# A change to a kernel

A Trainium2 kernel in raw Bass. Each change is traced through the code before it is run; then its result is given, and at the end why.

## The inputs

From the reference program:

~~~python
kernel_name = 'mk_gnn_preln_d4_gnn_r8_78c9fd'
~~~

The reference program's inputs, by name, type and shape:

~~~text
x: float32 [6250, 64]
src: int32 [206250]
dst: int32 [206250]
edge_type_16: int32 [206250]
edge_type_32: int32 [206250]
edge_weight: float32 [206250]
L1_gnn_beta: float32 [2]
L2_gnn_weight: float32 [16, 64, 64]
L3_gnn_basis: float32 [30, 64, 64]
L3_gnn_coeff: float32 [32, 30]
L3_gnn_self_weight: float32 [64, 64]
L3_gnn_bias: float32 [64]
~~~

## The kernel

This version passes the check below. Parts that the changes do not touch are left out, as marked.

~~~python
import concourse.bass as bass
from concourse import mybir
from contextlib import ExitStack
F32 = mybir.dt.float32
BF16 = mybir.dt.bfloat16
I32 = mybir.dt.int32
ALU = mybir.AluOpType
ACT = mybir.ActivationFunctionType
AX = mybir.AxisListType.X
P = 128
# ... lines 11 to 20 stand in the diff
RANGE = 40.0
class Plan:
    def __init__(self, nodes, edges, rel_a, rel_b, bases):
        self.nodes, self.edges = nodes, edges
        self.rel_a, self.rel_b, self.bases = rel_a, rel_b, bases
        self.blocks = -(-nodes // P)
        self.last = nodes - (self.blocks - 1) * P
        self.lanes, self.cols = P, -(-edges // P)
        self.full, self.rest = edges // self.cols, edges % self.cols
# ... lines 30 to 33 left out
            ends.append(min(ends[-1] + 12, self.stages))
        self.ends = sorted(set(ends))
# ... lines 36 to 46 stand in the diff
        self.rnd, self.slot = rnd, slot
        self.two, self.three, self.six = slot % 2, slot % 3, slot % PIPE
        self.g = rnd * ring + slot
def gnn_program(nc, x, src, dst, type_a, type_b, weight, beta, w_a, basis, coeff, w_self, bias, out):
    pl = Plan(x.shape[0], src.shape[0], w_a.shape[0], coeff.shape[0], basis.shape[0])
    NB, LANES, COLS, NI, NG = pl.blocks, pl.lanes, pl.cols, pl.items, pl.groups
    CH = pl.stage
    FULL = NB - 1 if pl.last < P else NB
    def scratch(name, shape, dt=F32):
# ... lines 56 to 61 left out
    ctx = ExitStack()
    with ctx:
        def sb(name, shape, dt=F32):
            return ctx.enter_context(nc.sbuf_tensor(name, shape, dt))
# ... lines 66 to 75 stand in the diff
        def zcol(k, dt=F32):
            return Z[0:LANES, k * COLS:(k + 1) * COLS].bitcast(dt) if dt != F32 else Z[0:LANES, k * COLS:(k + 1) * COLS]
# ... lines 78 to 84 left out
        typ_b = weights[0:LANES, 0:COLS].bitcast(I32)
        o = COLS + 2 * PC * P
# ... lines 87 to 92 stand in the diff
        basis_sb = pd[0:pl.bases, 0:D * D].bitcast(F32)
        relw_sb = pd[0:pl.rel_b, D * D:2 * D * D].bitcast(F32)
        o = 0
        x_sb = Z[:, o:o + NB * D].rearrange("p (b f) -> p b f", f=D)
# ... lines 97 to 102 left out
        sq = Z[:, o:o + NB * D].rearrange("p (b f) -> p b f", f=D)
        o += NB * ROW
        rows = Z[:, o:o + RING * ITEMS * ROW].rearrange("p (s j f) -> p s j f", s=RING, j=ITEMS)
        o += RING * ITEMS * ROW
# ... lines 107 to 119 stand in the diff
        ident = sb("ident", [P, P])
# ... lines 121 to 138 stand in the diff
        guard = sb("guard", [P, 1])
        node_no = sb("node_no", [P, 2])
# ... lines 141 to 147 stand in the diff
        pen_t = sb("pen_t", [P, 3, ITEMS * P], BF16)
        score = sb("score", [P, 3, ITEMS])
# ... lines 150 to 159 stand in the diff
        out_sum = sb("out_sum", [P, NB])
        col_a = sb("col_a", [P, NB])
        col_b = sb("col_b", [P, NB])
        col_c = sb("col_c", [P, NB])
# ... lines 164 to 176 stand in the diff
        iota_made, consts_made = sem("iota_made"), sem("consts_made")
        relw_made, relw_kept, relw_stored = sem("relw_made"), sem("relw_kept"), sem("relw_stored")
        pads_made, pads_stored = sem("pads_made"), sem("pads_stored")
        counted, offsets_made, first_made, first_col_made = sem("counted"), sem("offsets_made"), sem("first_made"), sem("first_col_made")
        first_col_kept, reached_made, block_made = sem("first_col_kept"), sem("reached_made"), sem("block_made")
        blocks_ready = sem("blocks_ready")
# ... lines 183 to 190 left out
        high_made, piece_made, piece_used, out_summed = sem("high_made"), sem("piece_made"), sem("piece_used"), sem("out_summed")
# ... lines 192 to 195 left out
        dve_asks_act, act_answers = sem("dve_asks_act"), sem("act_answers")
# ... lines 197 to 203 stand in the diff
        chunk_made = [sem(f"chunk_made{k}") for k in range(4)]
        chunk_kept = [sem(f"chunk_kept{k}") for k in range(4)]
# ... lines 206 to 208 left out
        gathered = [sem(f"gathered{s}") for s in range(RING)]
# ... lines 210 to 216 stand in the diff
            return n + 1 + CREDIT
        EDGE, AGNN, PLAIN = "edge", "agnn", "plain"
        class Pass:
            def __init__(self, kind, every, gather, own, column=0, table=None):
                self.kind, self.column, self.table = kind, column, table
                self.every = every * NG
                self.gather = gather * NG
# ... lines 224 to 269 stand in the diff
        ON_DVE = [(), (1,)]
# ... lines 271 to 276 left out
        def copy_piece(eng, copy, k, at, c):
            slot = at.slot * PER[k] + c
# ... lines 279 to 285 stand in the diff
            for s in chunk_stored:
                sp.sem_inc(s, 1)
            for s in chunk_kept:
                sp.sem_inc(s, 2)
            whole = pl.full * COLS
# ... lines 291 to 297 stand in the diff
                sp.dma_start(wgt_c[pl.full:P, pl.rest:COLS], weight[0:COLS - pl.rest].unsqueeze(0)).then_inc(loaded_w, 16)
            sp.dma_start(basis_sb, basis.rearrange("b i o -> b (i o)")).then_inc(loaded_basis, 16)
            sp.dma_start(coeff_t[:, :], coeff.rearrange("r b -> b r"), allow_slow_non_contiguous=True).then_inc(loaded_basis, 16)
            sp.dma_start(bias_sb[:, :], bias.unsqueeze(0).to_broadcast([P, D])).then_inc(loaded_small, 16)
# ... lines 302 to 382 left out
        def _(act):
# ... lines 384 to 397 left out
            def work(ps_):
                e, own = ps_.every, ps_.own
# ... lines 400 to 405 left out
                def penalty(at):
                    nc.scalar.activation(pen_t[:, at.three, :], p_t[:, at.two, 0:ITEMS * P], ACT.Identity,
                                         bias=neg_big[:, 0:1], scale=BIG).then_inc(pen_made, 1)
                def exponentials(at):
                    act.wait_ge(shift_made, done(own + at.g))
                    act.wait_ge(msg_made, done(ps_.gather + at.g - 2))
# ... lines 412 to 419 stand in the diff
                    nc.scalar.copy(score_b[:, at.two, :], score[:, at.three, :]).then_inc(scored_b, 1)
                def hot_widened(at):
                    act.wait_ge(summed, done(e + at.g - 2))
                    nc.scalar.copy(hot_f[:, at.two, :, :], hot[:, at.six, :, :]).then_inc(hot_f_made, 1)
                steps = []
# ... lines 425 to 465 left out
            root(col_a[:, :])
            build(1)
# ... lines 468 to 474 stand in the diff
            def link(ins):
                steps[0] += 1
                ins.then_inc(dve_step, 1)
                dve.wait_ge(dve_step, steps[0])
# ... lines 479 to 491 left out
            v.engine_nop().then_inc(tails_made, 1)
            dve.wait_ge(iota_made, 2)
            v.tensor_scalar(ident[:, :], iota[:, 0:P], lane[:, 0:1], None, ALU.is_equal)
            v.tensor_scalar(ident_b[:, :], iota[:, 0:P], lane[:, 0:1], None, ALU.is_equal)
# ... lines 496 to 505 stand in the diff
            dve.wait_ge(extremes_turned, 1)
            link(v.reduce_max(spread_of[:, 0:2], p_max[0:1, 0:2 * P].rearrange("p (k l) -> p k l", k=2), AX))
# ... lines 508 to 562 left out
            with dve.Fori(0, NB) as b:
                v.tensor_scalar(hot_c, bin_c, iota[0:LANES, bass.ds(b, 1)], None, ALU.is_equal, ALU.add,
                                accum_out=lane_bin[0:LANES, bass.ds(b, 1)]).then_inc(dve_step, 1)
                dve.wait_ge(dve_step, linked(b, 1, 1))
# ... lines 567 to 587 stand in the diff
                cut = slice(start * 2 * CH, end * 2 * CH)
                with dve.Fori(0, NB) as b:
                    run_from = bin_from[0:LANES, bass.ds(b, 1)]
                    v.tensor_scalar(hot_c[:, cut], bin_c[:, cut], iota[0:LANES, bass.ds(b, 1)], None, ALU.is_equal).then_inc(dve_step, 1)
# ... lines 592 to 606 left out
                link(v.tensor_scalar(tmp_i[:, cut], tmp_i[:, cut], 7, None, ALU.arith_shift_right))
# ... lines 608 to 613 stand in the diff
            link(v.tensor_copy(low_c, tmp_i))
# ... lines 615 to 628 left out
            def bc(col, n=D):
                return col.unsqueeze(2).to_broadcast([P, NB, n])
# ... lines 631 to 640 left out
            def agnn_table(k):
# ... lines 642 to 648 left out
                for part in range(3):
                    link(v.tensor_copy(unit3[:, part, :, :], unit[:, :, :]))
                    if part < 2:
# ... lines 652 to 658 stand in the diff
                def items(a, at):
                    return a[:, bass.ds(at.g * ITEMS, ITEMS)]
# ... lines 661 to 668 stand in the diff
                                        nodes, ALU.is_equal).then_inc(hot_f_direct, 1)
                def multiply(at):
                    dve.wait_ge(gathered[at.slot], (ps_.gathers(at) + 1) * (16 * ITEMS))
                    dve.wait_ge(dst_rows, done(ps_.own + at.g))
                    v.tensor_tensor(prod[:, at.two, :, :], rows[:, at.slot, :, 0:D], p_row[:, at.two, :, :],
                                    ALU.mult).then_inc(multiplied, 1)
                def dot_products(at):
                    dve.wait_ge(multiplied, done(ps_.own + at.g))
                    v.reduce_sum(dot[:, at.two, :], prod[:, at.two, :, :], AX).then_inc(dotted, 1)
                def scores(at):
                    dve.wait_ge(dotted, done(ps_.own + at.g))
# ... lines 680 to 696 stand in the diff
                def messages(at):
                    if ps_.softmax:
                        dve.wait_ge(exp_made, done(own + at.g))
                        factor, mass = expd[:, at.two, :], expd[:, at.two, :]
                    else:
                        dve.wait_ge(gathered[at.slot], (ps_.gathers(at) + 1) * (16 * ITEMS))
                        dve.wait_ge(summed, done(e + at.g - 2))
                        factor, mass = items(pdf[:, :, 3], at), items(pdf[:, :, 2], at)
                    v.tensor_copy(msg[:, at.two, :, D], mass)
# ... lines 706 to 727 stand in the diff
                    four = h_parts[:, two, :].rearrange("p (q f) -> p q f", f=D)
# ... lines 729 to 754 left out
            ask(v.engine_nop())
# ... lines 756 to 768 stand in the diff
                agnn_table(k)
# ... lines 770 to 773 left out
                link(v.scalar_tensor_tensor(out=h_sb[:, :, :], in0=acc[:, :, 0:D], scalar=0.0, in1=bc(col_a[:, :]),
                                            op0=ALU.max, op1=ALU.mult))
# ... lines 776 to 794 stand in the diff
                pe.sem_inc(s, CREDIT)
            mm = nc.tensor.matmul
            pe.wait_ge(consts_made, 1)
            pe.wait_ge(extremes_made, 1)
            for k in range(2):
                last = mm(p_max[0:1, k * P:(k + 1) * P], extremes[:, k:k + 1], ident[:, :], start=True, stop=True)
# ... lines 801 to 803 left out
            is_wide = nc.values_load_multi_w_load_instructions(
                wide[0:1, 0:1], engines=[pe.engine], min_val=0, max_val=1,
                skip_runtime_bounds_check_because="the result of a comparison")[1][0]
# ... lines 807 to 822 left out
            mm(p_cnt[:, 64:64 + NB], ones[0:LANES, :], lane_bin[0:LANES, :], start=True, stop=True).then_inc(offsets_made, 1)
# ... lines 824 to 842 stand in the diff
                    pe.wait_ge(hot_made, done(own + at.g))
                    for j in range(ITEMS):
# ... lines 845 to 856 stand in the diff
                    mm(p_v[:, at.two, 0:ITEMS * P], ident_b[:, :], pen_t[:, at.three, :], start=True, stop=False)
                    for j in range(ITEMS):
                        last = mm(p_v[:, at.two, j * P:(j + 1) * P], score_b[:, at.two, j:j + 1].to_broadcast([P, P]),
                                  ident_b[:, :], start=False, stop=j == ITEMS - 1)
                    last.then_inc(spread, 1)
# ... lines 862 to 893 stand in the diff
                    pe.wait_ge(blk_split, done(k * NB + at.g))
                    for q in range(2):
                        last = nc.tensor.transpose(p_turn[:, at.slot, q * P:(q + 1) * P], h_parts[:, at.slot, q * P:(q + 1) * P], ident_b[:, :])
                    last.then_inc(blk_turned, 1)
                def product(to, at, col, n):
                    for part, q in enumerate((0, 0, 1)):
                        last = mm(to, ht[:, at.slot, q * P:(q + 1) * P], w_parts[:, part, col:col + n],
                                  start=part == 0, stop=part == 2)
                    return last
                def products(at):
                    pe.wait_ge(ht_kept, done(k * NB + at.g))
                    if k == 1:
                        pe.wait_ge(self_added, done(at.g - 1))
                        product(p_sum[:, 0:D], at, WCOLS - D, D).then_inc(self_made, 1)
                    for c in range(PER[k]):
# ... lines 909 to 914 stand in the diff
                pe.wait_ge(units_made, k + 1)
# ... lines 916 to 921 left out
def kernel(x, src, dst, edge_type_16, edge_type_32, edge_weight, L1_gnn_beta, L2_gnn_weight,
# ... lines 923 to 926 left out
    given = dict(x=x, src=src, dst=dst, type_a=edge_type_16, type_b=edge_type_32, weight=edge_weight,
# ... lines 928 to 939 left out
~~~

## The check

Each version is built for the chip and then run in the instruction-level simulator with its race detector on. The run must end, and the outputs must be finite and agree with the reference within bounds. A version can fail by a data race, a semaphore race, a deadlock, NaN or inf, wrong values, a read of memory that it has not written, or a refusal by the build. The simulator fills memory that was never written with NaN and refuses most reads of bytes that still belong to an earlier tile.

## Change 1, to the kernel above

~~~diff
--- before.py
+++ after.py
@@ -11,10 +11,12 @@
 ITEMS = 3
 RING = 12
 PIPE = 6
+PART = 6
 CREDIT = 16
 D = 64
 ROW = D + 1
 FIELDS = 6
+PER_BANK = 7
 BIG = float(2 ** 100)
 LN_EPS = 1e-5
 NORM_EPS = 1e-12
@@ -36,11 +38,12 @@
         assert self.ends[0] > 1
         self.piece = max(c for c in range(1, 7) if self.cols % c == 0)
         slots = self.lanes * self.cols
-        most = (slots + self.blocks * (ITEMS * P - 1)) // (ITEMS * P)
-        self.groups = most
+        most = (slots + self.blocks * (P - 1)) // P
+        self.groups = -(-most // ITEMS)
         self.items = self.groups * ITEMS
-        self.ratio, self.shift = -(-2048 // ITEMS), 11
-        assert all(n * self.ratio >> self.shift == n // ITEMS for n in range(slots // P + ITEMS + 2))
+        self.banks = -(-self.blocks // PER_BANK)
+        assert self.blocks == self.banks * PER_BANK and self.banks < 8
+        assert all((b * 37) >> 8 == b // PER_BANK for b in range(self.blocks))
         assert self.last < P, "a row behind the last node serves the padding"
 class At:
     def __init__(self, rnd, slot, ring=RING):
@@ -66,10 +69,10 @@
         def sem(name):
             return ctx.enter_context(nc.semaphore(name))
         WCOLS = (pl.rel_a + pl.rel_b + 1) * D
-        ZW = max(8 * COLS, 2 * NB * D + NB * ROW + (RING + 2) * ITEMS * ROW + max(PIPE * ITEMS * P // 2, NB * D),
+        ZW = max(8 * COLS, 2 * NB * D + NB * ROW + (RING + 2) * ITEMS * ROW + PIPE * ITEMS * P // 2,
                  2 * NB * D + WCOLS)
         Z = sb("Z", [P, ZW])
-        pay_d = sb("pay_d", [P, max(COLS * (FIELDS + 1), NB * ROW + max(3 * NB * D // 2, 8 * 512))], I32)
+        pay_d = sb("pay_d", [P, max(COLS * (FIELDS + 1), NB * ROW + max(5 * NB * D // 2, 8 * 512))], I32)
         PC = pl.piece
         weights = sb("weights", [P, max(3 * WCOLS // 2, COLS + 2 * PC * (P + NB))])
         pd = sb("pd", [P, max(NI * FIELDS, 2 * D * D)], I32)
@@ -87,6 +90,7 @@
         low_hot = weights[0:LANES, COLS:o].rearrange("p (s c n) -> p s c n", s=2, c=PC)
         high_exp = weights[0:LANES, o:o + 2 * PC * NB].rearrange("p (s c n) -> p s c n", s=2, c=PC)
         low_c, high_c = hot_c, bin_c
+        item_tmp = Z[:, 6 * COLS:6 * COLS + NI]
         slot_d = sb("slot_d", [P, 2, CH, FIELDS + 1], I32)
         pdi = pd[:, 0:NI * FIELDS].rearrange("p (n f) -> p n f", f=FIELDS)
         pdf = pd[:, 0:NI * FIELDS].bitcast(F32).rearrange("p (n f) -> p n f", f=FIELDS)
@@ -107,13 +111,14 @@
         msg = Z[:, o:o + 2 * ITEMS * ROW].rearrange("p (s j f) -> p s j f", s=2, j=ITEMS)
         o += 2 * ITEMS * ROW
         hot = Z[:, o:o + PIPE * ITEMS * P // 2].bitcast(BF16).rearrange("p (s j n) -> p s j n", s=PIPE, j=ITEMS)
-        unit = Z[:, o:o + NB * D].rearrange("p (b f) -> p b f", f=D)
         acc = pay_d[:, 0:NB * ROW].bitcast(F32).rearrange("p (b f) -> p b f", f=ROW)
         unit3 = pay_d[:, NB * ROW:NB * ROW + 3 * NB * D // 2].bitcast(BF16).rearrange("p (k b f) -> p k b f", k=3, f=D)
+        unit = pay_d[:, NB * (ROW + 3 * D // 2):NB * (ROW + 5 * D // 2)].bitcast(F32).rearrange("p (b f) -> p b f", f=D)
         stg = pay_d[:, NB * ROW:NB * ROW + 8 * 512].bitcast(F32).rearrange("p (s c) -> p s c", s=8)
         w_f32 = Z[:, 2 * NB * D:2 * NB * D + WCOLS]
         w_parts = weights[:, 0:3 * WCOLS // 2].bitcast(BF16).rearrange("p (k c) -> p k c", k=3)
-        WIDE = max(512, NG)
+        WIDE = 512
+        CHUNKS = -(-NI // WIDE)
         iota = sb("iota", [P, WIDE])
         iota_b = sb("iota_b", [P, P], BF16)
         lane = sb("lane", [P, 1])
@@ -121,18 +126,18 @@
         ident_b = sb("ident_b", [P, P], BF16)
         before = sb("before", [P, P])
         ones = sb("ones", [P, P])
+        ones_b = sb("ones_b", [P, P], BF16)
+        zeros = sb("zeros", [P, P])
         neg_big = sb("neg_big", [P, 1])
         coeff_t = sb("coeff_t", [pl.bases, pl.rel_b])
         bias_sb = sb("bias_sb", [P, D])
         beta_sb = sb("beta_sb", [P, 2])
         lane_bin = sb("lane_bin", [P, NB])
-        bin_groups = sb("bin_groups", [P, NB])
-        bin_groups_i = sb("bin_groups_i", [P, NB], I32)
+        bin_items = sb("bin_items", [P, NB])
+        bin_items_i = sb("bin_items_i", [P, NB], I32)
         bin_first = sb("bin_first", [P, NB])
-        bin_zero = sb("bin_zero", [P, NB])
         bin_from = sb("bin_from", [P, NB])
-        first_col = sb("first_col", [NB, 1])
-        reached = sb("reached", [NB, NG])
+        first_col = sb("first_col", [NB, CHUNKS])
         extremes = sb("extremes", [P, 2])
         spread_of = sb("spread_of", [1, 3])
         wide = sb("wide", [1, 1], I32)
@@ -141,7 +146,10 @@
         cand = sb("cand", [P, P])
         node_max = sb("node_max", [P, P])
         block_max = sb("block_max", [P, 1])
-        block_d = sb("block_d", [1, NG], I32)
+        item_rows = sb("item_rows", [33, NI], I32)
+        block_of, place_of = item_rows[0:1, :], item_rows[32:33, :]
+        blocks, places = (block_of, NB - 1), (place_of, (pl.banks - 1) * 512 + (PER_BANK - 1) * ROW)
+        fresh = sb("fresh", [P, NI])
         idx = sb("idx", [P, RING, ITEMS], I32)
         hot_f = sb("hot_f", [P, 2, ITEMS, P])
         hot_t = sb("hot_t", [P, PIPE, ITEMS, P], BF16)
@@ -150,10 +158,12 @@
         score_b = sb("score_b", [P, 2, ITEMS], BF16)
         prod = sb("prod", [P, 2, ITEMS, D])
         dot = sb("dot", [P, 2, ITEMS])
-        gmax = sb("gmax", [P, 2])
-        new_max = sb("new_max", [P, 2], BF16)
-        rise = sb("rise", [P, 3])
-        keep = sb("keep", [P, PIPE])
+        gmax = sb("gmax", [P, 2, ITEMS])
+        run = sb("run", [P, RING * ITEMS])
+        new_max = sb("new_max", [P, 2, ITEMS], BF16)
+        rise = sb("rise", [P, 3, ITEMS])
+        keep = sb("keep", [P, PIPE, ITEMS])
+        reached = hot_t[0:NB, :, :, :].rearrange("p s j n -> p (s j n)")
         shifted = sb("shifted", [P, 2, ITEMS])
         expd = sb("expd", [P, 2, ITEMS])
         run_max = sb("run_max", [P, NB])
@@ -164,13 +174,17 @@
         h_parts = sb("h_parts", [P, 2, 4 * D], BF16)
         h_rest = sb("h_rest", [P, 2, D])
         ht = sb("ht", [P, 2, 2 * P], BF16)
-        pbig = ctx.enter_context(nc.psum_tensor("pbig", [P, 4, 512], F32))
+        ps = ctx.enter_context(nc.psum_tensor("ps", [P, 8, 512], F32))
+        pbig, prow, p_max, p_sum = ps[:, 0:4, :], ps[:, 4:6, :], ps[:, 6, :], ps[:, 7, :]
         p_v = pbig[:, 2:4, :]
         p_t = pbig[:, 0:2, 0:256].bitcast(BF16)
-        prow = ctx.enter_context(nc.psum_tensor("prow", [P, 2, 512], F32))
         p_row = prow[:, :, 0:ITEMS * D].rearrange("p s (j f) -> p s j f", j=ITEMS)
-        p_max = ctx.enter_context(nc.psum_tensor("p_max", [P, 512], F32))
-        p_sum = ctx.enter_context(nc.psum_tensor("p_sum", [P, 512], F32))
+        p_items = p_sum.rearrange("p (s c) -> p s c", s=2)
+        node_sums = ps[:, 0:pl.banks, :].rearrange("p a c -> p (a c)")
+        sums_7 = ps[:, 0:pl.banks, 0:PER_BANK * ROW].rearrange("p a (b f) -> p a b f", f=ROW)
+        block_ps = pbig.rearrange("p a c -> p (a c)")
+        def by_bank(a):
+            return a.rearrange("p (a b) f -> p a b f", b=PER_BANK)
         p_cnt, p_col, p_turn = prow[:, 0, :], prow[:, 1, :], prow[:, :, 0:P].bitcast(BF16)
         loaded_dst, loaded_src, loaded_w, loaded_types = sem("loaded_dst"), sem("loaded_src"), sem("loaded_w"), sem("loaded_types")
         loaded_basis, loaded_small = sem("loaded_basis"), sem("loaded_small")
@@ -197,7 +211,7 @@
         table_made, table_stored = sem("table_made"), sem("table_stored")
         units_made, sums_cleared = sem("units_made"), sem("sums_cleared")
         weights_loaded, weights_split = sem("weights_loaded"), sem("weights_split")
-        out_made, out_stored = sem("out_made"), sem("out_stored")
+        out_made, out_stored, ones_set, sums_closed = sem("out_made"), sem("out_stored"), sem("ones_set"), sem("sums_closed")
         blk_high, blk_less, blk_mid, blk_split = sem("blk_high"), sem("blk_less"), sem("blk_mid"), sem("blk_split")
         blk_turned, ht_kept = sem("blk_turned"), sem("ht_kept")
         self_made, self_added = sem("self_made"), sem("self_added")
@@ -210,7 +224,7 @@
         hot_made, turned, hot_t_made, pen_made = sem("hot_made"), sem("turned"), sem("hot_t_made"), sem("pen_made")
         hot_f_made, hot_f_direct = sem("hot_f_made"), sem("hot_f_direct")
         dst_rows, multiplied, dotted, scored, scored_b = sem("dst_rows"), sem("multiplied"), sem("dotted"), sem("scored"), sem("scored_b")
-        spread, group_max, max_made, risen, max_kept = sem("spread"), sem("group_max"), sem("max_made"), sem("risen"), sem("max_kept")
+        spread, group_max, max_made, risen, max_kept, scanned = sem("spread"), sem("group_max"), sem("max_made"), sem("risen"), sem("max_kept"), sem("scanned")
         keep_made, edge_max, shift_made, exp_made = sem("keep_made"), sem("edge_max"), sem("shift_made"), sem("exp_made")
         msg_made, summed, added = sem("msg_made"), sem("summed"), sem("added")
         def done(n):
@@ -224,46 +238,46 @@
                 self.nth = gather
                 self.own = own * NG
                 self.softmax, self.scaled = kind == AGNN, kind != PLAIN
-                self.block, self.local = block_d, pdf[:, :, 1]
+                self.local = pdf[:, :, 1]
             def gathers(self, at):
                 return self.nth * -(-(NG - at.slot) // RING) + at.rnd
         p_edge = Pass(EDGE, 0, 0, 0, 0, tables[0])
         p_agnn = [Pass(AGNN, 1, 1, 0, 0, tables[1]), Pass(AGNN, 2, 2, 1, 0, tables[2])]
         p_plain = [Pass(PLAIN, 3, 3, 1, 4, table_a), Pass(PLAIN, 4, 4, 2, 5, table_b)]
-        def run_pass(eng, steps, blocks=None, wanted=(0, 0), count=NG, ring=RING):
+        def run_pass(eng, steps, table=None, wanted=0, count=NG, ring=RING):
             low, high = min(o for o, _ in steps), max(o for o, _ in steps)
             first = -low
             rounds = (count - high - first) // ring
             def read(start, n):
                 return nc.values_load_multi_w_load_instructions(
-                    blocks[0:1, bass.ds(start, n)], engines=[eng.engine], min_val=0, max_val=NB - 1,
-                    skip_runtime_bounds_check_because="a count of bins, less one")[1]
+                    table[0][:, bass.ds(start * ITEMS, n * ITEMS)], engines=[eng.engine], min_val=0, max_val=table[1],
+                    skip_runtime_bounds_check_because="a block's number or its place in PSUM")[1]
             def edge(turns):
-                base = max(turns.start + wanted[0], 0)
-                n = min(turns.stop - 1 + wanted[1], count - 1) - base + 1
-                known = read(base, n) if blocks is not None and n > 0 else ()
+                base = max(turns.start + wanted, 0)
+                n = min(turns.stop - 1 + wanted, count - 1) - base + 1
+                known = read(base, n) if table is not None and n > 0 else ()
                 for i in turns:
                     for off, step in steps:
                         g = i + off
                         if 0 <= g < count:
                             at = At(g // ring, g % ring, ring)
-                            if base <= g < base + len(known):
-                                at.block = known[g - base]
+                            if table is not None and off == wanted:
+                                at.known = known[(g - base) * ITEMS:(g - base + 1) * ITEMS]
                             step(at)
             edge(range(-high, first))
             with eng.Fori(0, rounds) as t:
-                if blocks is not None:
-                    known = read(t * ring + (first + wanted[0]), ring + wanted[1] - wanted[0])
                 for k in range(ring):
+                    if table is not None and k % PART == 0:
+                        known = read(t * ring + (first + k + wanted), PART)
                     for off, step in steps:
                         g = first + k + off
                         at = At(t + g // ring, g % ring, ring)
-                        if blocks is not None and wanted[0] <= off <= wanted[1]:
-                            at.block = known[k + off - wanted[0]]
+                        if table is not None and off == wanted:
+                            at.known = known[k % PART * ITEMS:(k % PART + 1) * ITEMS]
                         step(at)
             rest = range(first + ring * rounds, count - low)
-            for i in range(0, len(rest), ring):
-                edge(rest[i:i + ring])
+            for i in range(0, len(rest), PART):
+                edge(rest[i:i + PART])
         PER = [pl.rel_a * D // 512, pl.rel_b * D // 512]
         CB = [[0] * PER[0], [NB * (c < PER[0]) for c in range(PER[1])]]
         BANKS = [4 // PER[0], 4 // PER[1]]
@@ -279,7 +293,8 @@
             eng.wait_ge(chunk_made[c], done(CB[k][c] + at.g))
             eng.wait_ge(chunk_stored[slot], (stores_before(k, slot) + at.rnd) * 16 + 1)
             copy(stg[:, slot, :], pbig[:, bank(k, at, c), :]).then_inc(chunk_kept[c], 1)
-        EACH = 16 * (1 + (pl.rest > 0))
+        LANE_CUTS = [c for c in ((0, pl.full // 16 * 16), (pl.full // 16 * 16, pl.full)) if c[0] < c[1]]
+        EACH = 16 * (len(LANE_CUTS) + (pl.rest > 0))
         block = ctx.enter_context(nc.Block())
         @block.sync
         def _(sp):
@@ -291,7 +306,9 @@
             sp.wait_ge(tails_made, 1)
             for to, given, loaded in ((wgt_c, weight, loaded_w), (dst_c, dst, loaded_dst), (src_c, src, loaded_src),
                                       (typ_c, type_a, loaded_types), (typ_b, type_b, loaded_types)):
-                sp.dma_start(to[0:pl.full, :], given[0:whole].rearrange("(p c) -> p c", c=COLS)).then_inc(loaded, 16)
+                laned = given[0:whole].rearrange("(p c) -> p c", c=COLS)
+                for start, end in LANE_CUTS:
+                    sp.dma_start(to[start:end, :], laned[start:end, :]).then_inc(loaded, 16)
                 if pl.rest:
                     sp.dma_start(to[pl.full:P, 0:pl.rest], given[whole:].unsqueeze(0)).then_inc(loaded, 16)
             if pl.rest:
@@ -412,8 +429,7 @@
                     nc.scalar.activation(expd[:, at.two, :], shifted[:, at.two, :], ACT.Exp).then_inc(exp_made, 1)
                 def factors(at):
                     act.wait_ge(risen, done(own + at.g))
-                    nc.scalar.activation(keep[:, at.six:at.six + 1], rise[:, at.three:at.three + 1], ACT.Exp,
-                                         scale=-1.0).then_inc(keep_made, 1)
+                    nc.scalar.activation(keep[:, at.six, :], rise[:, at.three, :], ACT.Exp).then_inc(keep_made, 1)
                 def scores_rounded(at):
                     act.wait_ge(spread, done(own + at.g - 2))
                     act.wait_ge(scored, done(own + at.g))
@@ -468,7 +484,7 @@
             work(p_plain[1])
         @block.vector
         def _(dve):
-            for s in (hot_made, hot_f_direct, multiplied, dotted, scored, group_max, max_made, risen, max_kept,
+            for s in (hot_made, hot_f_direct, multiplied, dotted, scored, group_max, max_made, risen, max_kept, scanned,
                       shift_made, msg_made, added, blk_high, blk_less, blk_mid, blk_split, self_added):
                 dve.sem_inc(s, CREDIT)
             steps = [0]
@@ -496,10 +512,11 @@
             v.tensor_scalar(before[:, :], iota[:, 0:P], lane[:, 0:1], None, ALU.is_gt)
             v.tensor_copy(iota_b[:, :], iota[:, 0:P])
             v.memset(ones[:, :], 1.0)
-            v.memset(bin_zero[:, :], 0.0)
+            v.memset(ones_b[:, :], 1.0)
+            v.memset(zeros[:, :], 0.0)
             link(v.memset(neg_big[:, :], -BIG))
             v.memset(lane_bin[:, :], 0.0).then_inc(consts_made, 1)
-            dve.wait_ge(loaded_w, 16 * (1 + 2 * (pl.rest > 0)))
+            dve.wait_ge(loaded_w, EACH + 16 * (pl.rest > 0))
             link(v.tensor_scalar(tmp_c, wgt_c, -1.0, None, ALU.mult))
             v.reduce_max(extremes[:, 0:1], wgt_c, AX)
             v.reduce_max(extremes[:, 1:2], tmp_c, AX).then_inc(extremes_made, 1)
@@ -567,21 +584,14 @@
             steps[0] += NB
             v.engine_nop().then_inc(counted, 1)
             dve.wait_ge(offsets_made, 1)
-            link(v.tensor_scalar(bin_groups_i[:, :], p_cnt[:, 64:64 + NB], float(P - 1), None, ALU.add))
-            link(v.tensor_scalar(bin_groups_i[:, :], bin_groups_i[:, :], 7, None, ALU.arith_shift_right))
-            link(v.tensor_scalar(bin_groups_i[:, :], bin_groups_i[:, :], float(ITEMS - 1), float(pl.ratio), ALU.add, ALU.mult))
-            link(v.tensor_scalar(bin_groups_i[:, :], bin_groups_i[:, :], pl.shift, None, ALU.arith_shift_right))
-            link(v.tensor_copy(bin_groups[:, :], bin_groups_i[:, :]))
-            link(v.tensor_tensor_scan(bin_first[:, :], bin_groups[:, :], bin_zero[:, :], 0.0, ALU.add, ALU.add))
-            link(v.tensor_tensor(bin_first[:, :], bin_first[:, :], bin_groups[:, :], ALU.subtract))
+            link(v.tensor_scalar(bin_items_i[:, :], p_cnt[:, 64:64 + NB], float(P - 1), None, ALU.add))
+            link(v.tensor_scalar(bin_items_i[:, :], bin_items_i[:, :], 7, None, ALU.arith_shift_right))
+            link(v.tensor_copy(bin_items[:, :], bin_items_i[:, :]))
+            link(v.tensor_tensor_scan(bin_first[:, :], bin_items[:, :], zeros[:, 0:NB], 0.0, ALU.add, ALU.add))
+            link(v.tensor_tensor(bin_first[:, :], bin_first[:, :], bin_items[:, :], ALU.subtract))
             v.engine_nop().then_inc(first_made, 1)
-            link(v.tensor_scalar(bin_from[:, :], bin_first[:, :], float(ITEMS * P), -1.0, ALU.mult, ALU.add))
+            link(v.tensor_scalar(bin_from[:, :], bin_first[:, :], float(P), -1.0, ALU.mult, ALU.add))
             link(v.tensor_tensor(bin_from[0:LANES, :], bin_from[0:LANES, :], p_cnt[0:LANES, 0:NB], ALU.add))
-            dve.wait_ge(first_col_made, 1)
-            link(v.tensor_copy(first_col[:, :], p_col[0:NB, 0:1]))
-            v.tensor_scalar(reached[:, :], iota[0:NB, 0:NG], first_col[:, 0:1], None, ALU.is_ge).then_inc(reached_made, 1)
-            dve.wait_ge(block_made, 1)
-            v.tensor_scalar(block_d[:, :], pbig[0:1, :, :].rearrange("p b c -> p (b c)")[:, 0:NG], -1.0, None, ALU.add).then_inc(blocks_ready, 1)
             link(v.memset(pos_c, 0.0))
             dve.wait_ge(loaded_types, 2 * EACH)
             for start, end in zip([0] + pl.ends, pl.ends):
@@ -608,6 +618,24 @@
                 link(v.scalar_tensor_tensor(out=payd[:, cut, FIELDS], in0=run_i[:, cut], scalar=float(NI), in1=tmp_i[:, cut],
                                             op0=ALU.mult, op1=ALU.add))
                 v.engine_nop().then_inc(pay_ready, 1)
+            dve.wait_ge(first_col_made, 1)
+            for c in range(CHUNKS):
+                link(v.tensor_scalar(first_col[:, c:c + 1], p_col[0:NB, 0:1], float(-c * WIDE), None, ALU.add))
+                n = min(WIDE, NI - c * WIDE)
+                last = v.tensor_scalar(reached[:, c * WIDE:c * WIDE + n], iota[0:NB, 0:n], first_col[:, c:c + 1], None, ALU.is_ge)
+            last.then_inc(reached_made, 1)
+            dve.wait_ge(block_made, 1)
+            link(v.tensor_copy(item_tmp, block_ps[:, 0:NI]))
+            link(v.tensor_tensor(fresh[:, 1:NI], item_tmp[:, 1:NI], item_tmp[:, 0:NI - 1], ALU.not_equal))
+            v.tensor_scalar(block_of, block_ps[0:1, 0:NI], -1.0, None, ALU.add)
+            link(v.tensor_scalar(place_of, block_ps[32:33, 0:NI], -1.0, 37.0, ALU.add, ALU.mult))
+            link(v.tensor_scalar(place_of, place_of, 8, None, ALU.arith_shift_right))
+            link(v.tensor_scalar(place_of, place_of, float(512 - PER_BANK * ROW), float(-ROW), ALU.mult, ALU.add))
+            link(v.scalar_tensor_tensor(out=place_of, in0=block_ps[32:33, 0:NI], scalar=float(ROW), in1=place_of,
+                                        op0=ALU.mult, op1=ALU.add))
+            v.memset(fresh[:, 0:1], -BIG)
+            link(v.tensor_scalar(fresh[:, 1:NI], fresh[:, 1:NI], -BIG, None, ALU.mult))
+            v.engine_nop().then_inc(blocks_ready, 1)
             link(v.tensor_scalar(tmp_i, src_c, 7, None, ALU.arith_shift_right))
             link(v.tensor_copy(high_c, tmp_i))
             link(v.tensor_scalar(tmp_i, src_c, 127, None, ALU.bitwise_and))
@@ -652,7 +680,7 @@
                         link(v.tensor_tensor(unit[:, :, :], unit[:, :, :], unit3[:, part, :, :], ALU.subtract))
                 v.engine_nop().then_inc(units_made, 1)
             def clear_sums():
-                v.memset(run_max[:, :], -BIG)
+                v.memset(run[:, :], -BIG)
                 link(v.memset(acc[:, :, :], 0.0))
             def work(ps_):
                 e, own = ps_.every, ps_.own
@@ -661,8 +689,10 @@
                 def one_hots(at):
                     nodes = items(ps_.local, at).unsqueeze(2).to_broadcast([P, ITEMS, P])
                     if ps_.softmax:
-                        v.tensor_tensor(hot[:, at.six, :, :], iota_b[:, :].unsqueeze(1).to_broadcast([P, ITEMS, P]),
-                                        nodes, ALU.is_equal).then_inc(hot_made, 1)
+                        for j in range(ITEMS):
+                            last = v.tensor_scalar(hot[:, at.six, j, :], iota_b[:, :], ps_.local[:, bass.ds(at.g * ITEMS + j, 1)],
+                                                   None, ALU.is_equal)
+                        last.then_inc(hot_made, 1)
                     else:
                         dve.wait_ge(summed, done(e + at.g - 2))
                         v.tensor_tensor(hot_f[:, at.two, :, :], iota[:, 0:P].unsqueeze(1).to_broadcast([P, ITEMS, P]),
@@ -680,17 +710,30 @@
                     v.tensor_tensor(score[:, at.three, :], dot[:, at.two, :], rows[:, at.slot, :, D], ALU.mult).then_inc(scored, 1)
                 def group_maxima(at):
                     dve.wait_ge(spread, done(own + at.g))
-                    v.reduce_max(gmax[:, at.two:at.two + 1], p_v[:, at.two, 0:ITEMS * P], AX).then_inc(group_max, 1)
+                    v.reduce_max(gmax[:, at.two, :], p_v[:, at.two, 0:ITEMS * P].rearrange("p (j e) -> p j e", j=ITEMS),
+                                 AX).then_inc(group_max, 1)
+                def run_at(at, k):
+                    k = (at.slot * ITEMS + k) % (RING * ITEMS)
+                    return run[:, k:k + 1]
                 def new_maxima(at):
-                    kept, group = run_max[:, bass.ds(at.block, 1)], gmax[:, at.two:at.two + 1]
+                    o = at.slot * ITEMS
                     dve.wait_ge(group_max, done(own + at.g))
-                    v.tensor_tensor(new_max[:, at.two:at.two + 1], kept, group, ALU.max).then_inc(max_made, 1)
-                    v.scalar_tensor_tensor(out=rise[:, at.three:at.three + 1], in0=kept, scalar=group, in1=kept,
-                                           op0=ALU.max, op1=ALU.subtract).then_inc(risen, 1)
+                    v.tensor_tensor_scan(run[:, o:o + ITEMS], items(fresh, at), gmax[:, at.two, :], run_at(at, -1),
+                                         ALU.add, ALU.max).then_inc(scanned, 1)
                 def keep_maxima(at):
-                    kept = run_max[:, bass.ds(at.block, 1)]
-                    dve.wait_ge(risen, done(own + at.g))
-                    v.tensor_tensor(kept, kept, gmax[:, at.two:at.two + 1], ALU.max).then_inc(max_kept, 1)
+                    o = at.slot * ITEMS
+                    dve.wait_ge(scanned, done(own + at.g))
+                    v.tensor_copy(new_max[:, at.two, :], run[:, o:o + ITEMS]).then_inc(max_made, 1)
+                    if at.slot == 0:
+                        v.tensor_tensor(rise[:, at.three, 0:1], run_at(at, -1), run_at(at, 0), ALU.subtract)
+                        v.tensor_tensor(rise[:, at.three, 1:ITEMS], run[:, o:o + ITEMS - 1], run[:, o + 1:o + ITEMS],
+                                        ALU.subtract).then_inc(max_kept, 1)
+                    else:
+                        v.tensor_tensor(rise[:, at.three, :], run[:, o - 1:o + ITEMS - 1], run[:, o:o + ITEMS],
+                                        ALU.subtract).then_inc(max_kept, 1)
+                def rises(at):
+                    dve.wait_ge(max_kept, done(own + at.g))
+                    v.tensor_tensor(rise[:, at.three, :], rise[:, at.three, :], items(fresh, at), ALU.add).then_inc(risen, 1)
                 def less_maxima(at):
                     dve.wait_ge(edge_max, done(own + at.g))
                     v.tensor_tensor(shifted[:, at.two, :], score[:, at.three, :], p_max[:, 0:ITEMS], ALU.subtract).then_inc(shift_made, 1)
@@ -706,22 +749,25 @@
                     v.tensor_tensor(msg[:, at.two, :, 0:D], rows[:, at.slot, :, 0:D],
                                     factor.unsqueeze(2).to_broadcast([P, ITEMS, D]), ALU.mult).then_inc(msg_made, 1)
                 def sums(at):
-                    b = at.block
                     dve.wait_ge(summed, done(e + at.g))
-                    if ps_.softmax:
-                        v.scalar_tensor_tensor(out=acc[:, b, :], in0=acc[:, b, :], scalar=keep[:, at.six:at.six + 1],
-                                               in1=p_sum[:, 0:ROW], op0=ALU.mult, op1=ALU.add).then_inc(added, 1)
-                    else:
-                        v.tensor_tensor(acc[:, b, :], acc[:, b, :], p_sum[:, 0:ROW], ALU.add).then_inc(added, 1)
+                    dve.wait_ge(keep_made, done(own + at.g))
+                    for j in range(ITEMS):
+                        of_block = acc[:, bass.ds(at.known[j], 1), :].rearrange("p b f -> p (b f)")
+                        last = v.scalar_tensor_tensor(out=of_block, in0=of_block, scalar=keep[:, at.six, j:j + 1],
+                                                      in1=p_items[:, at.two, j * ROW:(j + 1) * ROW], op0=ALU.mult, op1=ALU.add)
+                    last.then_inc(added, 1)
                 if ps_.kind == PLAIN:
-                    run_pass(dve, [(1, one_hots), (-1, sums)], ps_.block, (-1, -1))
+                    run_pass(dve, [(1, one_hots)])
                 elif ps_.kind == EDGE:
-                    run_pass(dve, [(1, one_hots), (0, messages), (-1, sums)], ps_.block, (-1, -1))
+                    run_pass(dve, [(1, one_hots), (0, messages)])
                 else:
                     steps = [(-3, sums), (-1, less_maxima), (3, one_hots), (0, group_maxima), (1, multiply), (0, new_maxima),
-                             (1, dot_products), (0, keep_maxima), (1, scores), (-1, messages)]
-                    run_pass(dve, steps, ps_.block, (-3, 0))
-                dve.wait_ge(added, done(e + NG - 1))
+                             (1, dot_products), (0, keep_maxima), (1, scores), (0, rises), (-1, messages)]
+                    run_pass(dve, steps, blocks, -3)
+                if ps_.softmax:
+                    dve.wait_ge(added, done(own + NG - 1))
+                else:
+                    dve.wait_ge(sums_closed, own + 1)
             def build(k):
                 def split(at):
                     n, two = k * NB + at.g, at.slot
@@ -756,13 +802,12 @@
             link(v.reciprocal(col_a[:, :], col_a[:, :]))
             v.tensor_tensor(tab_0, h_sb[:, :, :], bc(col_a[:, :]), ALU.mult).then_inc(table_made, 1)
             dve.wait_ge(bins_loaded_d, 16)
-            clear_sums()
             work(p_edge)
-            link(v.tensor_scalar(col_a[:, :], acc[:, :, D], 1e-30, None, ALU.max))
+            link(v.tensor_scalar(by_bank(col_a[:, :].unsqueeze(2)), sums_7[:, :, :, D:ROW], 1e-30, None, ALU.max))
             ask(v.engine_nop())
             link(v.reciprocal(col_a[:, :], col_a[:, :]))
-            link(v.tensor_tensor(acc[:, :, 0:D], acc[:, :, 0:D], bc(col_a[:, :]), ALU.mult))
-            link(v.tensor_tensor(x_sb[:, :, :], x_sb[:, :, :], acc[:, :, 0:D], ALU.add))
+            link(v.tensor_tensor(by_bank(sq), sums_7[:, :, :, 0:D], by_bank(bc(col_a[:, :])), ALU.mult))
+            link(v.tensor_tensor(x_sb[:, :, :], x_sb[:, :, :], sq, ALU.add))
             layer_norm()
             dve.wait_ge(loaded_small, 32)
             for k in range(2):
@@ -776,19 +821,17 @@
             link(v.tensor_tensor(x_sb[:, :, :], x_sb[:, :, :], h_sb[:, :, :], ALU.add))
             layer_norm()
             build(0)
-            v.memset(rows[:, :, :, D], 1.0)
-            clear_sums()
+            v.memset(rows[:, :, :, D], 1.0).then_inc(ones_set, 1)
             work(p_plain[0])
-            link(v.tensor_tensor(x_sb[:, :, :], x_sb[:, :, :], acc[:, :, 0:D], ALU.add))
+            link(v.tensor_tensor(by_bank(x_sb), by_bank(x_sb), sums_7[:, :, :, 0:D], ALU.add))
             layer_norm()
             link(v.tensor_tensor(x_sb[:, :, :], x_sb[:, :, :], bias_sb[:, :].unsqueeze(1).to_broadcast([P, NB, D]), ALU.add))
             build(1)
-            clear_sums()
             work(p_plain[1])
-            link(v.tensor_scalar(col_a[:, :], acc[:, :, D], 1.0, None, ALU.max))
+            link(v.tensor_scalar(by_bank(col_a[:, :].unsqueeze(2)), sums_7[:, :, :, D:ROW], 1.0, None, ALU.max))
             link(v.reciprocal(col_a[:, :], col_a[:, :]))
-            link(v.tensor_tensor(acc[:, :, 0:D], acc[:, :, 0:D], bc(col_a[:, :]), ALU.mult))
-            v.tensor_tensor(x_sb[:, :, :], x_sb[:, :, :], acc[:, :, 0:D], ALU.add).then_inc(out_made, 1)
+            link(v.tensor_tensor(by_bank(sq), sums_7[:, :, :, 0:D], by_bank(bc(col_a[:, :])), ALU.mult))
+            v.tensor_tensor(x_sb[:, :, :], x_sb[:, :, :], sq, ALU.add).then_inc(out_made, 1)
         @block.tensor
         def _(pe):
             for s in (turned, dst_rows, spread, edge_max, summed, blk_turned, self_made, *chunk_made):
@@ -824,19 +867,19 @@
             pe.wait_ge(first_made, 1)
             mm(p_col[0:NB, 0:1], bin_first[0:1, :], ones[0:1, 0:1], start=True, stop=True).then_inc(first_col_made, 1)
             pe.wait_ge(reached_made, 1)
-            for c in range(0, NG, 512):
-                n = min(512, NG - c)
-                last = mm(pbig[0:1, c // 512, 0:n], ones[0:NB, 0:1], reached[:, c:c + n], start=True, stop=True)
+            for c in range(CHUNKS):
+                n = min(WIDE, NI - c * WIDE)
+                last = mm(pbig[:, c, 0:n], ones_b[0:NB, :], reached[:, c * WIDE:c * WIDE + n], start=True, stop=True)
             last.then_inc(block_made, 1)
             pe.sem_inc(piece_used, 2)
-            mm(p_sum[:, 0:NB], ones[:, :], bin_zero[:, :], start=True, stop=False)
+            mm(p_sum[:, 0:NB], ones[:, :], zeros[:, 0:NB], start=True, stop=False)
             def sum_piece(at):
                 pe.wait_ge(piece_made, at.g + 1)
                 for c in range(PC):
                     last = mm(p_sum[:, 0:NB], low_hot[:, at.slot, c, :], high_exp[:, at.slot, c, :], start=False, stop=False)
                 last.then_inc(piece_used, 1)
             run_pass(pe, [(0, sum_piece)], count=COLS // PC, ring=2)
-            mm(p_sum[:, 0:NB], ones[:, :], bin_zero[:, :], start=False, stop=True).then_inc(out_summed, 1)
+            mm(p_sum[:, 0:NB], ones[:, :], zeros[:, 0:NB], start=False, stop=True).then_inc(out_summed, 1)
             def work(ps_):
                 e, own = ps_.every, ps_.own
                 def turned_hots(at):
@@ -845,12 +888,11 @@
                         last = nc.tensor.transpose(p_t[:, at.two, j * P:(j + 1) * P], hot[:, at.six, j, :], ident_b[:, :])
                     last.then_inc(turned, 1)
                 def rows_of_destinations(at):
-                    b = at.block
                     pe.wait_ge(hot_t_made, done(own + at.g))
                     for j in range(ITEMS):
                         for part in range(3):
-                            last = mm(p_row[:, at.two, j, :], hot_t[:, at.six, j, :], unit3[:, part, b, :],
-                                      start=part == 0, stop=part == 2)
+                            of_block = unit3[:, part, bass.ds(at.known[j], 1), :].rearrange("p b f -> p (b f)")
+                            last = mm(p_row[:, at.two, j, :], hot_t[:, at.six, j, :], of_block, start=part == 0, stop=part == 2)
                     last.then_inc(dst_rows, 1)
                 def spread_scores(at):
                     pe.wait_ge(scored_b, done(own + at.g))
@@ -862,32 +904,39 @@
                 def maxima_of_edges(at):
                     pe.wait_ge(max_made, done(own + at.g))
                     for j in range(ITEMS):
-                        last = mm(p_max[:, j:j + 1], hot_t[:, at.six, j, :], new_max[:, at.two:at.two + 1],
+                        last = mm(p_max[:, j:j + 1], hot_t[:, at.six, j, :], new_max[:, at.two, j:j + 1],
                                   start=True, stop=True)
                     last.then_inc(edge_max, 1)
+                def sums_per_item(at):
+                    pe.wait_ge(added, done(own + at.g - 2))
+                    pe.wait_ge(hot_f_made, done(own + at.g))
+                    pe.wait_ge(msg_made, done(ps_.gather + at.g))
+                    for j in range(ITEMS):
+                        last = mm(p_items[:, at.two, j * ROW:(j + 1) * ROW], hot_f[:, at.two, j, :], msg[:, at.two, j, :],
+                                  start=True, stop=True)
+                    last.then_inc(summed, 1)
                 def sums_per_node(at):
-                    pe.wait_ge(added, done(e + at.g - 1))
-                    if ps_.softmax:
-                        pe.wait_ge(hot_f_made, done(own + at.g))
-                    else:
-                        pe.wait_ge(hot_f_direct, done(own + at.g))
+                    pe.wait_ge(hot_f_direct, done(own + at.g))
                     if ps_.scaled:
                         pe.wait_ge(msg_made, done(ps_.gather + at.g))
                     else:
                         pe.wait_ge(gathered[at.slot], (ps_.gathers(at) + 1) * (16 * ITEMS))
                     for j in range(ITEMS):
-                        if ps_.scaled:
-                            given = msg[:, at.two, j, :]
-                        else:
-                            given = rows[:, at.slot, j, :]
-                        last = mm(p_sum[:, 0:given.shape[1]], hot_f[:, at.two, j, :], given,
-                                  start=j == 0, stop=j == ITEMS - 1)
+                        given = msg[:, at.two, j, :] if ps_.scaled else rows[:, at.slot, j, :]
+                        last = mm(node_sums[:, bass.ds(at.known[j], ROW)], hot_f[:, at.two, j, :], given, start=False, stop=False)
                     last.then_inc(summed, 1)
                 if ps_.softmax:
                     run_pass(pe, [(-1, maxima_of_edges), (0, spread_scores), (1, rows_of_destinations),
-                                  (-2, sums_per_node), (2, turned_hots)], ps_.block, (1, 1))
+                                  (-2, sums_per_item), (2, turned_hots)], blocks, 1)
                 else:
-                    run_pass(pe, [(0, sums_per_node)])
+                    if ps_.kind == PLAIN:
+                        pe.wait_ge(ones_set, 1)
+                    for a in range(pl.banks):
+                        mm(ps[:, a, :], zeros[0:1, :], iota[0:1, :], start=True, stop=False)
+                    run_pass(pe, [(0, sums_per_node)], places, 0)
+                    for a in range(pl.banks):
+                        last = mm(ps[:, a, :], zeros[0:1, :], iota[0:1, :], start=False, stop=True)
+                    last.then_inc(sums_closed, 1)
             def build(k):
                 first_col_of = (0, pl.rel_a * D)[k]
                 def turn_blocks(at):
@@ -909,6 +958,8 @@
                         pe.wait_ge(chunk_kept[c], CB[k][c] + at.g + 3 - BANKS[k])
                         product(pbig[:, bank(k, at, c), :], at, first_col_of + c * 512, 512).then_inc(chunk_made[c], 1)
                 run_pass(pe, [(1, turn_blocks), (0, products)], count=NB, ring=2)
+                for c in range(PER[k]):
+                    pe.wait_ge(chunk_kept[c], CB[k][c] + NB + 2)
             pe.wait_ge(blocks_ready, 1)
             work(p_edge)
             for k in range(2):
~~~

### Trace

1. Hunks in order.
   - Constants and Plan: `PART`, `PER_BANK`; `groups` now counts items per block, not groups of three; `banks` is asserted below 8.
   - Z and pay_d: `unit` moves from Z to pay_d; `item_tmp` is placed at Z column 6*COLS.
   - Small tiles: `ones_b`, `zeros`, `bin_items`, `first_col` by CHUNKS, `item_rows` (33 partitions), `fresh`, `run`, and wider `gmax`, `new_max`, `rise`, `keep`; `reached` aliases hot_t.
   - PSUM: one `ps` of 8 banks; pbig is banks 0-3, prow 4-5, p_max 6, p_sum 7; `p_items` halves bank 7; `node_sums` spans `pl.banks` banks.
   - Semaphores: `ones_set`, `sums_closed`, `scanned`.
   - run_pass: one `wanted` offset, 18 registers per read.
   - Loads: lane cuts, with EACH changed to match.
   - ACT: `factors` over three columns.
   - DVE: item tables, scan, `rises`, per-item `sums`, end waits.
   - PE: `sums_per_item`, accumulation in PSUM for edge and plain passes, chunk_kept waits after build.

2. Are the item tables right? `block_ps` holds v = b+1. `place_of` is (v-1)*37, then >>8, which gives q = b//7. For b=48, 1776>>8 = 6. Then q*(512-455) - 65, plus 65*v, equals 57q + 65b = 512q + 65r with b = 7q+r. For b=0 that is 0; for b=8 it is 577 = 512+65; for b=48, 3072+390. The bound `(pl.banks - 1) * 512 + (PER_BANK - 1) * ROW` fits. A 65-column output ends at most at column 455 of its bank, so one matmul stays in one bank. PSUM row 32 feeds SBUF row 32, so the start quadrants agree. The chain is linked, and the nop increments blocks_ready after it.

3. Does `item_tmp` overwrite something live? Lines 78 to 84, which place the columns, are left out, so this is not decided here.

4. Register reads. In the DVE softmax pass, low=-3, high=3, first=3, wanted=-3. The first edge has i from -3 to 2, so g = i-3 is always negative and no `sums` runs. In the loop, k=0 reads groups from t*12+0, and k=6 reads from t*12+6. Index `k % PART * ITEMS` at k=7 is 3, which is group t*12+7. For PE, first=2, wanted=1, the read starts at t*12+3+k and the step's g is 3+k. The remainder is cut in sixes with base = start+wanted. The indices agree.

5. Maxima arithmetic. Column 35 of `run` starts at -BIG from clear_sums. At a fresh item the scan takes state-2^100, then the max with gmax, and gmax is at least -2^100, so the old block is forgotten. `rise` at a fresh item with prev=s and new=-BIG gives 2^100-2^100 = 0 and keep=1, but that block's acc is still 0. Otherwise rise is very negative and keep is 0. No inf arises.

6. Is `rise` reused too soon, with three slots? keep_maxima(g+3) runs in DVE iteration g+3, whose first step sums(g) has `dve.wait_ge(keep_made, done(own + at.g))`. ACT has then read slot g. The credit of keep_made stands among ACT's left-out lines.

7. Is bank 7 safe in the softmax pass? PE writes `p_items[:, at.two, ...]` after `pe.wait_ge(added, done(own + at.g - 2))`. So writing group g=5 (half 1) needs only sums(3) finished. DVE may then be reading group 4 from half 0. Other waits before that PE step, in its turn, are max_made(6), scored_b(7), hot_t_made(8), hot_f_made(5) and msg_made(5). The DVE ones come from its iteration 6, while sums(4) belongs to iteration 7. Nothing orders the two, and both halves lie in bank 7 on the same partitions. The Trainium skill's PSUM page says a TensorE write and a VectorE read in one bank and quadrant collide even at disjoint columns. The old wait was `added` of g-1, so the overlap is new. Whether it happens depends on timing: DVE reads group 4 once `summed` allows it, and PE must reach group 5's matmuls within that time.

8. Zeroing for the edge and plain passes. `mm(ps[:, a, :], zeros[0:1, :], iota[0:1, :], start=True, stop=False)` covers 512 columns and 128 partitions of each bank with 0 and sets the bits. All later matmuls have start=False, so they add. For p_edge, earlier DVE readers of the zeroed banks precede blocks_ready, which PE awaits. For p_plain[0], `ones_set` follows DVE's work, and the loop over chunk_kept to NB+2 covers ACT's copies out of pbig. In build(1), blk_split follows DVE's read of sums_7. This part holds.

9. Does the reader's wait on `sums_closed` match? The line is `dve.wait_ge(sums_closed, own + 1)`, and PE has `last.then_inc(sums_closed, 1)` once per non-softmax pass, after the closing matmuls. The local `own` comes from `e, own = ps_.every, ps_.own`, and Pass sets `self.own = own * NG`. So own counts groups, while sums_closed counts passes.
   - p_edge = Pass(EDGE, 0, 0, 0, ...): own = 0, wait for 1. PE gives 1. Good.
   - p_plain[0] = Pass(PLAIN, 3, 3, 1, ...): own = NG, wait for NG+1. After this pass PE has given 2.
   - p_plain[1] has own = 2*NG, wait for 2*NG+1. The final value could be only 3.

10. Could NG be 1, or could a credit lift sums_closed? blocks is a multiple of 7, so at least 7, and cols is at least 2 by `self.ends[0] > 1` or at the very least 1. With cols=1, most = (128 + 7*127)//128 = 7, and groups = 3. So the wait is for at least 4 and 2 is available. The credit loops of DVE and PE do not name sums_closed. It is a new name, so no untouched line can increment it. Nothing else meets the wait.

11. What follows the stall? DVE halts after work(p_plain[0])'s one_hots, before `x_sb` takes sums_7. PE finishes the plain pass, goes to build(1), and in turn_blocks waits for blk_split of block NB, which DVE would make in build(1). ACT and the stores wait behind that. No engine can raise sums_closed to NG+1, since PE's next increment lies past build(1). The cycle closes on every schedule.

12. Remaining places. `keep` has six slots and is read three groups later. The closing DVE wait for softmax is `added` at own+NG-1, and PE and DVE index `added` by own throughout, so that one matches. `unit` and `unit3` in pay_d are disjoint: NB*ROW+3*NB*D/2 is where unit begins, and the term for them in the allocation grew to 5*NB*D/2, which covers both.

13. Weighing. The bank 7 overlap in the softmax passes comes earlier in the program but needs the two engines to meet in time, or a detector that works on whole banks. The wait on `own + 1` in the first plain pass can never be met on any schedule. Forecast: a hang there, with the bank conflict as the alternative.

Verdict before the run: it deadlocks (chance of passing: 2 in 100).

### Result

The version failed with a data race.

~~~text
RaceCondition: Single-core race (core 0)
READ(pay_d) without proper synchronization with prior op WRITE(pay_d) which is DVE instruction #4095, but this READ is only synchronized with DVE instructions through #4090.
Prior Instruction I-4784 : DVE TensorScalarPtr out=[dt.float32@pay_d_set:R[DVE_tmp_4782][[11284, 128], [1, 65]]] in=[dt.float32@pay_d_set:R[DVE_tmp_4782][[11284, 128], [1, 65]], dt.float32@keep_set:[[18, 128], [1, 1]], dt.float32@ps_set+3584:[[4096, 128], [1, 65]]] op0=AluOpType.mult reverse0=False op1=AluOpType.add reverse1=False apply_transpose=False is_tensor_scalar_addr=False is_scalar_tensor_tensor=True is_tensor_tensor_scan=False negate_second_output=False 
Current Instruction I-4791 : DVE TensorScalarPtr out=[dt.float32@pay_d_set:R[DVE_tmp_4789][[11284, 128], [1, 65]]] in=[dt.float32@pay_d_set:R[DVE_tmp_4789][[11284, 128], [1, 65]], dt.float32@keep_set+1:[[18, 128], [1, 1]], dt.float32@ps_set+3649:[[4096, 128], [1, 65]]] op0=AluOpType.mult reverse0=False op1=AluOpType.add reverse1=False apply_transpose=False is_tensor_scalar_addr=False is_scalar_tensor_tensor=True is_tensor_tensor_scan=False negate_second_output=False 
~~~

## Trying a fix

Prior write I-4784 (DVE #4095) and read I-4791 are consecutive items of `sums`: keep columns 0 and 1, PSUM offsets 3584 and 3649. Both address `acc` through a register, so neighbouring items may name one block. The change replaced one update per group by three, with no wait between them; synchronization reaches only #4090. Each item must wait for its predecessor, inside the loop too. The new wait `added` of g-2 also leaves the last two groups' updates unordered and permits step 7's bank 7 overlap; g-1 supplies both orders, at PE's existing step. Separately, step 9's `sums_closed` count must be `own // NG + 1`, or the plain passes still hang.

~~~diff
--- before.py
+++ after.py
@@ -216,4 +216,5 @@
         blk_turned, ht_kept = sem("blk_turned"), sem("ht_kept")
         self_made, self_added = sem("self_made"), sem("self_added")
+        item_added = sem("item_added")
         chunk_made = [sem(f"chunk_made{k}") for k in range(4)]
         chunk_kept = [sem(f"chunk_kept{k}") for k in range(4)]
@@ -753,7 +754,11 @@
                     dve.wait_ge(keep_made, done(own + at.g))
                     for j in range(ITEMS):
+                        if j > 0:
+                            dve.wait_ge(item_added, (own + at.g) * (ITEMS - 1) + j)
                         of_block = acc[:, bass.ds(at.known[j], 1), :].rearrange("p b f -> p (b f)")
                         last = v.scalar_tensor_tensor(out=of_block, in0=of_block, scalar=keep[:, at.six, j:j + 1],
                                                       in1=p_items[:, at.two, j * ROW:(j + 1) * ROW], op0=ALU.mult, op1=ALU.add)
+                        if j < ITEMS - 1:
+                            last.then_inc(item_added, 1)
                     last.then_inc(added, 1)
                 if ps_.kind == PLAIN:
@@ -768,5 +773,5 @@
                     dve.wait_ge(added, done(own + NG - 1))
                 else:
-                    dve.wait_ge(sums_closed, own + 1)
+                    dve.wait_ge(sums_closed, own // NG + 1)
             def build(k):
                 def split(at):
@@ -909,5 +914,5 @@
                     last.then_inc(edge_max, 1)
                 def sums_per_item(at):
-                    pe.wait_ge(added, done(own + at.g - 2))
+                    pe.wait_ge(added, done(own + at.g - 1))
                     pe.wait_ge(hot_f_made, done(own + at.g))
                     pe.wait_ge(msg_made, done(ps_.gather + at.g))
~~~

Two increments of `item_added` per group match the waits 2*(own+g)+1 and +2, while `added` keeps one increment per group. PE's g-1 wait precedes `summed` for g, so groups are ordered; DVE needs only the earlier `summed` to supply it, so no cycle forms. The plain waits become 2 and 3. Risks are one more semaphore, registers for the extra wait expressions, and a later race among left-out lines that this one hid. A pass is more likely than not. Chance of passing: 70 in 100.

The patched version passed the check.

The pass confirms the patched version as a whole; no hunk was tested alone, and it was not run on a chip. The patch cures the race and keeps the sums per item. It gives up PE's filling of one half of bank 7 while DVE reads the other, so the halves of `p_items` now buy nothing. The forecast's "DVE needs only the earlier `summed`" is false: `sums` also does `dve.wait_ge(keep_made, done(own + at.g))`.

## Why change 1 failed

The rule is that an in-place update on VectorE must be ordered after the update before it when both may touch the same words, such as by a wait on that update, by an explicit drain or by a chain of waits through another engine. The Trainium skill's VectorE page says that DRAIN does not make a same-engine read-after-write safe. The stale reads measured there are a scalar operand and a tile's tail, not an equal-length in-place pass, so harm on a chip is unclear.

Before the change there was one update of `acc` per group, and PE waited for `added` of g-1 before it raised `summed` for g.

The second fault, which no run showed, has its own rule: a wait must count what its semaphore counts, and `sums_closed` counts passes, not groups.

The trace in hindsight. No step visited the ordering inside `sums`. Step 7 treated the function only as a reader of bank 7, and step 12 passed on to buffer sizes. The diff showed the danger: a block number per item, three in-place updates, and one increment after the third. `link` on dependent DVE operations elsewhere showed that waits are needed.

Step 13's forecast fell with that omission. It rightly placed the softmax passes earlier, but knew only the bank 7 overlap there. `p_agnn` runs before `p_plain[0]`, so the race is met before the stall.

Step 1 misreads `groups`: it still counts groups of three items. What changed is that each block is padded to a whole item, no longer to a whole group. Step 10 uses the right formula, so nothing rested on the slip.

Steps 9 to 11 hold on recount. That hang was never reached in a run; the patched version has `own // NG + 1`. Step 7's overlap also stands in the failing version, where no run showed it; the patched version keeps the halves but waits for `added` of g-1. Step 7 did not ask what else that wait had ordered: in the last two turns of the pass DVE has only `sums` left, and no other wait there orders one group's update before the next.

To carry over. When one update per group becomes several in-place updates at run-time indices on VectorE, check whether their indices can be equal and whether some wait, direct or through another engine, or an explicit drain orders each update after the one before. Rank a fault by the pass in which it is met first.
